# A change to a kernel

A Trainium2 kernel in Tile for eight cores. Each change is traced through the code before it is run; then its result is given, and at the end why.

## The inputs

From the reference program:

~~~python
kernel_name = 'mk_vit_tower_d1_tok_img768_r4_17024e'
~~~

The reference program's inputs, by name, type and shape, before any split over the cores:

~~~text
x: bfloat16 [16, 3, 96, 96]
L0_tok_ln_weight: bfloat16 [3840]
L0_tok_ln_bias: bfloat16 [3840]
L0_tok_proj_weight: bfloat16 [192, 3840]
L0_tok_proj_bias: bfloat16 [192]
L0_attn_w_qkv: bfloat16 [192, 2304]
L0_attn_scale: bfloat16 [12]
L0_attn_w_out: bfloat16 [768, 192]
L0_attn_b_out: bfloat16 [192]
L0_ffn_Ws: bfloat16 [192, 9]
L0_ffn_bs: bfloat16 [9]
L0_ffn_W1: bfloat16 [9, 192, 768]
L0_ffn_b1: bfloat16 [9, 768]
L0_ffn_W2: bfloat16 [9, 768, 192]
L0_ffn_b2: bfloat16 [9, 192]
~~~

## The kernel

This version passes the check below. Lines that stand in the diff are not repeated here, as marked.

~~~python
from concourse import mybir
F32 = mybir.dt.float32
BF = mybir.dt.bfloat16
U32 = mybir.dt.uint32
AF = mybir.ActivationFunctionType
ALU = mybir.AluOpType
AX = mybir.AxisListType
CORES = ("core_a", "core_b", "hbm")
SHIFTS = ((0, 0), (0, -1), (0, 1), (-1, 0), (1, 0))
T = 72
BIG = 1.0e30
def input_shard_spec():
    return {
        "x": (CORES, None, None, None),
        "L0_tok_proj_weight": (CORES, None),
    }
# ... lines 17 to 75 stand in the diff
                            fill=0.0, base=0, channel_multiplier=1)
    dg = sb.tile([100, 2, 36], F32, name="dg")
    nc.gpsimd.memset(dg[:], 0.0)
    for b in range(2):
        p0, p1 = (0, 64) if b == 0 else (64, 100)
        for i, val in enumerate((-BIG, -4.0 * BIG)):
            nc.gpsimd.affine_select(out=dg[p0:p1, i, :], in_=dg[p0:p1, i, :], pattern=[[-1, 36]],
# ... lines 83 to 178 stand in the diff
    ms = sb.tile([T, 2], F32, name="ms")
    nc.vector.tensor_scalar(out=ms[:], in0=pst[0:T, 0:2], scalar1=1.0 / 3840.0, scalar2=None, op0=ALU.mult)
# ... lines 181 to 203 stand in the diff
            nc.tensor.matmul(psa[0:T, 0:192], lhsT=xt[:, 3 * g + c, :],
                             rhs=every[:, :, c * 96 + g * 24:c * 96 + g * 24 + 24],
                             start=(i == 0), stop=(i == 11))
    tt = sb.tile([T, 192], F32, name="tt")
    nc.vector.scalar_tensor_tensor(out=tt[:], in0=s12[:, 0:192], scalar=nmr[:], in1=s12[:, 192:384], op0=ALU.mult, op1=ALU.add)
    h1 = sb.tile([T, 192], F32, name="h1")
    nc.vector.scalar_tensor_tensor(out=h1[:], in0=psa[0:T, 0:192], scalar=r0[:], in1=tt[:], op0=ALU.mult, op1=ALU.add)
    def layernorm_t(h, name, rows):
        bs = sb.tile([T, 6], F32, name=name + "bs")
# ... lines 213 to 272 stand in the diff
                                   op0=ALU.mult, op1=ALU.add)
    m8 = sb.tile([100, 12, 8], F32, name="m8")
    nd2 = sb.tile([100, 12, 36], F32, name="nd2")
    for h in range(12):
        nc.vector.max(m8[:, h, :], nd[:, h, :])
    for h in range(12):
        nc.vector.match_replace(nd2[:, h, :], m8[:, h, :], nd[:, h, :], BIG)
    z = sb.tile([100, 12, 36], F32, name="z")
    nc.vector.scalar_tensor_tensor(out=z[:], in0=nd2[:], scalar=-1.0,
                                   in1=seM[:].unsqueeze(1).to_broadcast([100, 12, 36]), op0=ALU.mult, op1=ALU.add)
    mx = sb.tile([100, 12], F32, name="mx")
    nc.vector.tensor_reduce(mx[:], z[:], axis=AX.X, op=ALU.max)
    z2 = sb.tile([100, 12, 36], F32, name="z2")
    nc.vector.tensor_tensor(out=z2[:], in0=z[:], in1=mx[:].unsqueeze(2).to_broadcast([100, 12, 36]), op=ALU.subtract)
    ex = sb.tile([100, 12, 36], BF, name="ex")
    nc.scalar.activation(ex[:], z2[:], AF.Exp)
    sm = sb.tile([100, 12], F32, name="sm")
    nc.vector.tensor_reduce(sm[:], ex[:], axis=AX.X, op=ALU.add)
    rs = sb.tile([100, 12], F32, name="rs")
    nc.vector.reciprocal(rs[:], sm[:])
# ... lines 293 to 336 stand in the diff
    nc.vector.reciprocal(pr[:], lsum[:])
    gt = sb.tile([T, 9], F32, name="gt")
    nc.vector.tensor_scalar(out=gt[:], in0=iota[:], scalar1=lif[:], scalar2=pr[:], op0=ALU.is_equal, op1=ALU.mult)
# ... lines 340 to 369 stand in the diff
        cc.remote_dma_broadcast_einops(fin[:], res[:], remote_sem=recv, repeat="R p f -> S p R f")
        cc.wait_inc(recv, 16, acquire=[fin[:]])
    nc.sync.dma_start(out=out[:, :, :].rearrange("(r b) n d -> (b n) r d", r=8), in_=fin[:])
~~~

## The check

Each version is built for the chip and then run in the instruction-level simulator with its race detector on. The run must end, and the outputs must be finite and agree with the reference within bounds. A version can fail by a data race, a semaphore race, a deadlock, NaN or inf, wrong values, a read of memory that it has not written, or a refusal by the build. The simulator fills memory that was never written with NaN and refuses most reads of bytes that still belong to an earlier tile. Tile gives a tile its slot at its first write; tiles of one tag take their slots in the order in which the code first writes them, while other ready work may be reordered; a deadlock over slots is found when the kernel is built.

## Change 1, to the kernel above

~~~diff
--- before.py
+++ after.py
@@ -17,59 +17,144 @@
 def kernel(tc, ins, outs):
     nc = tc.nc
     pool = tc.sbuf_pool(name="sbuf", bufs=1)
-    ps1 = tc.psum_pool(name="ps1", bufs=4)
-    ps2 = tc.psum_pool(name="ps2", bufs=2)
-    hpool = tc.sbuf_pool(name="hp", bufs=3)
-    with pool as sb, ps1 as pa, ps2 as pb2, hpool as hp:
-        _body(tc, nc, ins, outs, sb, pa, pb2, hp)
-def _body(tc, nc, ins, outs, sb, pa, pb2, hp):
+    psum = tc.psum_pool(name="psum", bufs=2)
+    hpool = tc.sbuf_pool(name="hp", bufs=4)
+    with pool as sb, psum as pp, hpool as hp:
+        with tc.manual_schedule():
+            _body(tc, nc, ins, outs, sb, pp, hp)
+def _body(tc, nc, ins, outs, sb, pp, hp):
     out = outs[0]
-    def bank(shape, dt, name):
-        return pa.tile(shape, dt, name=name, tag="bank")
-    def bank2(shape, dt, name):
-        return pb2.tile(shape, dt, name=name, tag="bank2")
+    def bank(tag, shape, dt, name):
+        return pp.tile(shape, dt, name=name, tag=tag, bufs={"h": 3, "y": 2, "m": 3}[tag])
     wn = sb.tile([96, 960], BF, name="wn")
     lw = sb.tile([96, 960], BF, name="lw")
     lb = sb.tile([96, 960], BF, name="lb")
-    nc.sync.dma_start(out=wn[:], in_=ins["L0_tok_proj_weight"][:, :].rearrange("d (g j) -> (d g) j", g=4))
+    xa = sb.tile([72, 10, 98], BF, name="xa")
+    wqkv = ins["L0_attn_w_qkv"]
+    wqa = sb.tile([128, 2304], BF, name="wqa")
+    wqb = sb.tile([64, 2304], BF, name="wqb")
     def bc24(v):
         return v[:].rearrange("(g j) -> g j", g=4).unsqueeze(0).to_broadcast([24, 4, 960])
-    nc.scalar.dma_start(out=lw[:], in_=bc24(ins["L0_tok_ln_weight"]))
-    xa = sb.tile([36, 18, 98], BF, name="xa")
-    nc.gpsimd.memset(xa[:, 0:1, :], 0.0)
-    nc.gpsimd.memset(xa[:, 17:18, :], 0.0)
-    nc.gpsimd.memset(xa[:, 1:17, 0:1], 0.0)
-    nc.gpsimd.memset(xa[:, 1:17, 97:98], 0.0)
-    xrows = ins["x"][:, :, :, :].rearrange("b c y x -> (b c y) x")
-    xg = xrows.rearrange("(p u) x -> p u x", u=16)
-    nc.sync.dma_start(out=xa[:, 1:17, 1:97], in_=xg)
-    nc.scalar.dma_start(out=lb[:], in_=bc24(ins["L0_tok_ln_bias"]))
-    nc.sync.dma_start(out=xa[1:36, 0, 1:97], in_=xg[0:35, 15, :])
-    nc.scalar.dma_start(out=xa[0:35, 17, 1:97], in_=xg[1:36, 0, :])
-    nc.scalar.preload_act_table_set("natural_log_exp_and_others")
+    nc.gpsimd.memset(xa[:, :, 0:1], 0.0)
+    nc.gpsimd.memset(xa[:, :, 97:98], 0.0)
+    nc.gpsimd.memset(xa[:, 0, :], 0.0)
+    nc.gpsimd.memset(xa[:, 9, :], 0.0)
+    xg = ins["x"][:, :, :, :].rearrange("b c y x -> (b c y) x").rearrange("(p u) x -> p u x", u=8)
+    nc.sync.dma_start(out=wn[:], in_=ins["L0_tok_proj_weight"][:, :].rearrange("d (g j) -> (d g) j", g=4))
+    nc.sync.dma_start(out=lw[:], in_=bc24(ins["L0_tok_ln_weight"]))
+    nc.sync.dma_start(out=xa[:, 1:9, 1:97], in_=xg)
+    nc.sync.dma_start(out=xa[1:72, 0, 1:97], in_=xg[0:71, 7, :])
+    nc.sync.dma_start(out=xa[0:71, 9, 1:97], in_=xg[1:72, 0, :])
+    nc.sync.dma_start(out=lb[:], in_=bc24(ins["L0_tok_ln_bias"]))
+    nc.sync.dma_start(out=wqa[:], in_=wqkv[0:128, :])
+    wl = sb.tile([96, 168, 15], BF, name="wl")
+    nc.vector.memset(wl[:], 0.0)
+    mine = sb.tile([108, 312], BF, name="mine")
+    nc.vector.memset(mine[:, 288:312], 0.0)
+    edge = sb.tile([72, 2, 6], F32, name="edge")
+    nc.gpsimd.memset(edge[:], 1.0)
+    for i, base in enumerate((0, -11)):
+        nc.gpsimd.affine_select(out=edge[:, i, :], in_=edge[:, i, :], pattern=[[-12, 6]], compare_op=ALU.not_equal,
+                                fill=0.0, base=base, channel_multiplier=1)
+    emask = sb.tile([72, 2], F32, name="emask")
+    nc.vector.tensor_reduce(emask[:], edge[:], axis=AX.X, op=ALU.min)
     ident = sb.tile([128, 128], BF, name="ident")
     nc.gpsimd.memset(ident[:], 1.0)
     nc.gpsimd.affine_select(out=ident[:], in_=ident[:], pattern=[[-1, 128]], compare_op=ALU.is_equal,
                             fill=0.0, base=0, channel_multiplier=1)
-    wl = sb.tile([96, 147, 15], BF, name="wl")
-    nc.vector.memset(wl[:], 0.0)
-    mine = sb.tile([108, 312], BF, name="mine")
-    nc.vector.memset(mine[:, 288:312], 0.0)
-    onesp = sb.tile([1, 147], BF, name="onesp")
+    selg = sb.tile([96, 24], BF, name="selg")
+    with nc.allow_low_precision("0/1 values"):
+        nc.vector.tensor_reduce(selg[:], ident[0:96, 0:96].rearrange("p (d g) -> p d g", g=4), axis=AX.X, op=ALU.add)
+    onesp = sb.tile([1, 168], BF, name="onesp")
     nc.gpsimd.memset(onesp[:], 0.0)
     nc.gpsimd.memset(onesp[:, 37:109].rearrange("p (a b) -> p a b", b=18)[:, :, 1:17], 1.0)
     ones = sb.tile([1, 128], BF, name="ones")
     nc.gpsimd.memset(ones[:], 1.0)
-    edge = sb.tile([36, 2, 6], F32, name="edge")
-    nc.gpsimd.memset(edge[:], 1.0)
-    for i, base in enumerate((0, -5)):
-        nc.gpsimd.affine_select(out=edge[:, i, :], in_=edge[:, i, :], pattern=[[-6, 6]], compare_op=ALU.not_equal,
-                                fill=0.0, base=base, channel_multiplier=1)
-    emask = sb.tile([36, 2], F32, name="emask")
-    nc.vector.tensor_reduce(emask[:], edge[:], axis=AX.X, op=ALU.min)
-    selg = sb.tile([96, 24], BF, name="selg")
-    with nc.allow_low_precision("0/1 values"):
-        nc.vector.tensor_reduce(selg[:], ident[0:96, 0:96].rearrange("p (d g) -> p d g", g=4), axis=AX.X, op=ALU.add)
+    nc.scalar.preload_act_table_set("exp_and_others")
+    def at(dy, dx):
+        o = 1 + (1 - dy) * 18 - dx
+        return slice(o, o + 128)
+    cnt = sb.tile([108, 1], BF, name="cnt")
+    psc = bank("m", [128, 512], F32, "psc")
+    for s, (dy, dx) in enumerate(SHIFTS):
+        nc.tensor.matmul(psc[:, 0:1], lhsT=onesp[:, at(dy, dx)], rhs=ones[:, 0:1],
+                         start=(s == 0), stop=(s == 4))
+    nc.vector.tensor_copy(cnt[:], psc[0:108, 0:1])
+    inner = wl[:, 37:109, :].rearrange("p (a b) c -> p a b c", b=18)[:, :, 1:17, :].rearrange("p a b c -> p a (b c)")
+    nc.vector.tensor_tensor(out=inner,
+                            in0=wn[:].rearrange("p (a b) -> p a b", a=4),
+                            in1=lw[:].rearrange("p (a b) -> p a b", a=4), op=ALU.mult)
+    psg = [bank("h", [128, 512], F32, f"psg{i}") for i in range(2)]
+    def fold(c):
+        o = psg[0][:, c * 96:(c + 1) * 96] if c < 2 else psg[1][:, 0:96]
+        for s, (dy, dx) in enumerate(SHIFTS):
+            nc.tensor.matmul(o, lhsT=wl[:, at(dy, dx), 3 * s + c], rhs=ident[0:96, 0:96],
+                             start=(s == 0), stop=(s == 4))
+    for c in range(3):
+        fold(c)
+    st = sb.tile([96, 2], F32, name="st")
+    stb = sb.tile([96, 2], BF, name="stb")
+    junk = sb.tile([96, 960], BF, name="junk")
+    nc.scalar.activation(junk[:].rearrange("p (a b) -> p a b", a=4), inner,
+                         AF.Identity, accum_out=st[:, 0:1])
+    nc.gpsimd.tensor_scalar(out=xa[:, 0, :], in0=xa[:, 0, :], scalar1=emask[:, 0:1], scalar2=None, op0=ALU.mult)
+    nc.gpsimd.tensor_scalar(out=xa[:, 9, :], in0=xa[:, 9, :], scalar1=emask[:, 1:2], scalar2=None, op0=ALU.mult)
+    xw = sb.tile([72, 6, 180], BF, name="xw")
+    for w in range(6):
+        eng = nc.vector.tensor_copy if w < 4 else nc.gpsimd.tensor_copy
+        eng(xw[:, w, :].rearrange("p (u v) -> p u v", v=18), xa[:, :, 16 * w:16 * w + 18])
+    nc.vector.tensor_copy(mine[:, 0:192].rearrange("p (c g d) -> p c g d", c=2, g=4),
+                          psg[0][0:108, 0:192].rearrange("p (c d g) -> p c g d", c=2, g=4))
+    junk2 = sb.tile([96, 960], BF, name="junk2")
+    nc.vector.tensor_tensor_reduce(junk2[:], wn[:], lb[:], 1.0, 0.0, ALU.mult, ALU.add, accum_out=st[:, 1:2])
+    nc.scalar.copy(mine[:, 192:288].rearrange("p (g d) -> p g d", g=4),
+                   psg[1][0:108, 0:96].rearrange("p (d g) -> p g d", g=4))
+    nc.vector.tensor_copy(stb[:], st[:])
+    psx = [bank("y", [128, 6, 72], BF, f"psx{g}") for g in range(2)]
+    for g in range(2):
+        for w in range(6):
+            nc.tensor.transpose(psx[g][0:108, w, :], xw[:, w, 72 * g:72 * g + 108], ident[0:72, 0:72])
+    pss = bank("m", [128, 512], F32, "pss")
+    nc.tensor.matmul(pss[0:2, 0:24], lhsT=stb[:], rhs=selg[:], start=True, stop=True)
+    nc.vector.tensor_copy(mine[0:2, 288:312], pss[0:2, 0:24])
+    every = sb.tile([108, 8, 312], BF, name="every")
+    with tc.collective(replica_groups=[list(range(8))], shared_outs=[every[:]], sems=1) as cc:
+        (recv,) = cc.sems
+        cc.remote_dma_broadcast_einops(every[:], mine[:], remote_sem=recv, repeat="R p f -> S p R f")
+        cc.wait_inc(recv, 16, acquire=[every[:]])
+    def gate(t):
+        nc.vector.tensor_copy(t, mine[0:1, 0:1])
+    pbias = sb.tile([1, 192], BF, name="pbias")
+    obias = sb.tile([1, 192], BF, name="obias")
+    scq = sb.tile([128, 6], BF, name="scq")
+    wo = sb.tile([128, 6, 192], BF, name="wo")
+    wsa = sb.tile([128, 9], BF, name="wsa")
+    wsb = sb.tile([65, 9], BF, name="wsb")
+    b2 = sb.tile([9, 192], BF, name="b2")
+    gate(pbias[0:1, 0:1])
+    nc.sync.dma_start(out=pbias[:], in_=ins["L0_tok_proj_bias"][:].unsqueeze(0))
+    nc.sync.dma_start(out=wqb[:], in_=wqkv[128:192, :])
+    sce = ins["L0_attn_scale"][:].rearrange("(j e) -> e j", e=2)
+    for e in range(2):
+        nc.sync.dma_start(out=scq[64 * e:64 * e + 64, :], in_=sce[e:e + 1, :].to_broadcast([64, 6]))
+    nc.sync.dma_start(out=wo[:], in_=ins["L0_attn_w_out"][:, :].rearrange("(j p) d -> p j d", p=128))
+    nc.sync.dma_start(out=obias[:], in_=ins["L0_attn_b_out"][:].unsqueeze(0))
+    w1a = [sb.tile([128, 3, 768], BF, name=f"w1a{i}") for i in range(3)]
+    w1b = [sb.tile([65, 3, 768], BF, name=f"w1b{i}") for i in range(3)]
+    w2 = [sb.tile([128, 3, 3, 384], BF, name=f"w2{i}") for i in range(3)]
+    for i in range(3):
+        es = slice(3 * i, 3 * i + 3)
+        nc.sync.dma_start(out=w1a[i][:], in_=ins["L0_ffn_W1"][es, 0:128, :].rearrange("e k f -> k e f"))
+        nc.sync.dma_start(out=w1b[i][0:64], in_=ins["L0_ffn_W1"][es, 128:192, :].rearrange("e k f -> k e f"))
+        nc.sync.dma_start(out=w1b[i][64:65], in_=ins["L0_ffn_b1"][es, :].unsqueeze(0))
+        if i == 0:
+            nc.sync.dma_start(out=wsa[:], in_=ins["L0_ffn_Ws"][0:128, :])
+            nc.sync.dma_start(out=wsb[0:64, :], in_=ins["L0_ffn_Ws"][128:192, :])
+            nc.sync.dma_start(out=wsb[64:65, :], in_=ins["L0_ffn_bs"][:].unsqueeze(0))
+            nc.sync.dma_start(out=b2[:], in_=ins["L0_ffn_b2"][:, :])
+        for k in range(3):
+            nc.sync.dma_start(out=w2[i][:, k], in_=ins["L0_ffn_W2"][3 * i + k, :, :].rearrange(
+                "(a p s) d -> p a (s d)", a=3, s=2))
     sel2 = sb.tile([2, 2, T], BF, name="sel2")
     nc.gpsimd.memset(sel2[:], 1.0)
     nc.gpsimd.affine_select(out=sel2[:], in_=sel2[:], pattern=[[-1, 2], [0, T]], compare_op=ALU.is_equal,
@@ -83,96 +168,21 @@
                                     compare_op=ALU.not_equal, fill=val, base=0, channel_multiplier=1)
     iota = sb.tile([T, 9], F32, name="iota")
     nc.gpsimd.iota(iota[:], pattern=[[1, 9]], base=0, channel_multiplier=0, allow_small_or_imprecise_dtypes=True)
-    def at(dy, dx):
-        o = 1 + (1 - dy) * 18 - dx
-        return slice(o, o + 108)
-    cnt = sb.tile([108, 1], BF, name="cnt")
-    psc = bank([128, 512], F32, "psc")
-    for s, (dy, dx) in enumerate(SHIFTS):
-        nc.tensor.matmul(psc[0:108, 0:1], lhsT=onesp[:, at(dy, dx)], rhs=ones[:, 0:1],
-                         start=(s == 0), stop=(s == 4))
-    nc.vector.tensor_copy(cnt[:], psc[0:108, 0:1])
-    inner = wl[:, 37:109, :].rearrange("p (a b) c -> p a b c", b=18)[:, :, 1:17, :].rearrange("p a b c -> p a (b c)")
-    nc.vector.tensor_tensor(out=inner,
-                            in0=wn[:].rearrange("p (a b) -> p a b", a=4),
-                            in1=lw[:].rearrange("p (a b) -> p a b", a=4), op=ALU.mult)
-    psg = bank([128, 512], F32, "psg")
-    for c in range(3):
-        for s, (dy, dx) in enumerate(SHIFTS):
-            nc.tensor.matmul(psg[0:108, c * 96:(c + 1) * 96],
-                             lhsT=wl[:, at(dy, dx), 3 * s + c],
-                             rhs=ident[0:96, 0:96], start=(s == 0), stop=(s == 4))
-    st = sb.tile([96, 2], F32, name="st")
-    stb = sb.tile([96, 2], BF, name="stb")
-    junk = sb.tile([96, 960], BF, name="junk")
-    nc.scalar.activation(junk[:].rearrange("p (a b) -> p a b", a=4), inner,
-                         AF.Identity, accum_out=st[:, 0:1])
-    junk2 = sb.tile([96, 960], BF, name="junk2")
-    nc.vector.tensor_tensor_reduce(junk2[:], wn[:], lb[:], 1.0, 0.0, ALU.mult, ALU.add, accum_out=st[:, 1:2])
-    nc.vector.tensor_copy(stb[:], st[:])
-    pss = bank([128, 512], F32, "pss")
-    nc.tensor.matmul(pss[0:2, 0:24], lhsT=stb[:], rhs=selg[:], start=True, stop=True)
-    nc.vector.tensor_copy(mine[:, 0:288].rearrange("p (c g d) -> p c g d", c=3, g=4),
-                          psg[0:108, 0:288].rearrange("p (c d g) -> p c g d", c=3, g=4))
-    nc.vector.tensor_copy(mine[0:2, 288:312], pss[0:2, 0:24])
-    every = sb.tile([108, 8, 312], BF, name="every")
-    with tc.collective(replica_groups=[list(range(8))], shared_outs=[every[:]], sems=1) as cc:
-        (recv,) = cc.sems
-        cc.remote_dma_broadcast_einops(every[:], mine[:], remote_sem=recv, repeat="R p f -> S p R f")
-        cc.wait_inc(recv, 16, acquire=[every[:]])
-    wqkv = ins["L0_attn_w_qkv"]
-    wqa = sb.tile([128, 2304], BF, name="wqa")
-    wqb = sb.tile([64, 2304], BF, name="wqb")
-    nc.sync.dma_start(out=wqa[:], in_=wqkv[0:128, :])
-    nc.sync.dma_start(out=wqb[:], in_=wqkv[128:192, :])
-    pbias = sb.tile([1, 192], BF, name="pbias")
-    obias = sb.tile([1, 192], BF, name="obias")
-    nc.scalar.dma_start(out=pbias[:], in_=ins["L0_tok_proj_bias"][:].unsqueeze(0))
-    nc.scalar.dma_start(out=obias[:], in_=ins["L0_attn_b_out"][:].unsqueeze(0))
-    scq = sb.tile([128, 6], BF, name="scq")
-    sce = ins["L0_attn_scale"][:].rearrange("(j e) -> e j", e=2)
-    for e in range(2):
-        nc.scalar.dma_start(out=scq[64 * e:64 * e + 64, :], in_=sce[e:e + 1, :].to_broadcast([64, 6]))
-    wo = sb.tile([128, 6, 192], BF, name="wo")
-    nc.sync.dma_start(out=wo[:], in_=ins["L0_attn_w_out"][:, :].rearrange("(j p) d -> p j d", p=128))
-    wsa = sb.tile([128, 9], BF, name="wsa")
-    wsb = sb.tile([65, 9], BF, name="wsb")
-    b2 = sb.tile([9, 192], BF, name="b2")
-    nc.scalar.dma_start(out=wsa[:], in_=ins["L0_ffn_Ws"][0:128, :])
-    nc.scalar.dma_start(out=wsb[0:64, :], in_=ins["L0_ffn_Ws"][128:192, :])
-    nc.scalar.dma_start(out=wsb[64:65, :], in_=ins["L0_ffn_bs"][:].unsqueeze(0))
-    nc.scalar.dma_start(out=b2[:], in_=ins["L0_ffn_b2"][:, :])
-    w1a = [sb.tile([128, 3, 768], BF, name=f"w1a{i}") for i in range(3)]
-    w1b = [sb.tile([65, 3, 768], BF, name=f"w1b{i}") for i in range(3)]
-    w2 = [sb.tile([128, 3, 6, 192], BF, name=f"w2{i}") for i in range(3)]
-    for i in range(3):
-        es = slice(3 * i, 3 * i + 3)
-        nc.sync.dma_start(out=w1a[i][:], in_=ins["L0_ffn_W1"][es, 0:128, :].rearrange("e k f -> k e f"))
-        nc.sync.dma_start(out=w1b[i][0:64], in_=ins["L0_ffn_W1"][es, 128:192, :].rearrange("e k f -> k e f"))
-        nc.sync.dma_start(out=w1b[i][64:65], in_=ins["L0_ffn_b1"][es, :].unsqueeze(0))
-        nc.sync.dma_start(out=w2[i][:], in_=ins["L0_ffn_W2"][es, :, :].rearrange("e (p c) d -> p e c d", c=6))
-    nc.vector.tensor_scalar(out=xa[:, 0, :], in0=xa[:, 0, :], scalar1=emask[:, 0:1], scalar2=None, op0=ALU.mult)
-    nc.vector.tensor_scalar(out=xa[:, 17, :], in0=xa[:, 17, :], scalar1=emask[:, 1:2], scalar2=None, op0=ALU.mult)
-    psx = bank([128, 4, 6, 36], BF, "psx")
-    xw = sb.tile([36, 6, 324], BF, name="xw")
-    for w in range(6):
-        eng = nc.vector.tensor_copy if w < 4 else nc.scalar.copy
-        eng(xw[:, w, :].rearrange("p (u v) -> p u v", v=18), xa[:, :, 16 * w:16 * w + 18])
-    for w in range(6):
-        for g in range(4):
-            nc.tensor.transpose(psx[0:108, g, w, :], xw[:, w, 72 * g:72 * g + 108], ident[0:36, 0:36])
+    ebase = sb.tile([T, 9], F32, name="ebase")
+    nc.gpsimd.memset(ebase[:], 2.718281828459045)
+    ones65 = sb.tile([65, T], BF, name="ones65")
+    nc.gpsimd.memset(ones65[64:65, :], 1.0)
     xt = sb.tile([108, 12, T], BF, name="xt")
-    for g in range(4):
+    for gp in range(2):
         for b in range(2):
-            o = xt[:, 3 * g:3 * g + 3, 36 * b:36 * b + 36].rearrange("p c (h w) -> p c h w", w=6)
-            i = psx[0:108, g, :, 18 * b:18 * b + 18].rearrange("p w (c h) -> p c h w", c=3)
-            if b == 0:
-                nc.vector.tensor_copy(o, i)
-            else:
-                nc.scalar.copy(o, i)
+            for g2, eng in ((0, nc.vector.tensor_copy), (1, nc.scalar.copy)):
+                g = 2 * gp + g2
+                o = xt[:, 3 * g:3 * g + 3, 36 * b:36 * b + 36].rearrange("p c (h w) -> p c h w", w=6)
+                i = psx[g2][0:108, :, 36 * b:36 * b + 36].rearrange("p w (c h q) -> p q c h w", c=3, q=2)[:, gp]
+                eng(o, i)
     xq = sb.tile([108, 12, T], BF, name="xq")
     nc.vector.tensor_tensor(out=xq[:], in0=xt[:], in1=xt[:], op=ALU.mult)
-    pst = bank([128, 512], F32, "pst")
+    pst = bank("m", [128, 512], F32, "pst")
     for k, src in enumerate((xt, xq)):
         for i in range(12):
             nc.tensor.matmul(pst[0:T, k:k + 1], lhsT=src[:, i, :], rhs=cnt[:], start=(i == 0), stop=(i == 11))
@@ -181,23 +191,21 @@
     m2 = sb.tile([T, 1], F32, name="m2")
     nc.vector.tensor_tensor(out=m2[:], in0=ms[:, 0:1], in1=ms[:, 0:1], op=ALU.mult)
     v0 = sb.tile([T, 1], F32, name="v0")
-    nc.vector.scalar_tensor_tensor(out=v0[:], in0=ms[:, 1:2], scalar=1e-5, in1=m2[:], op0=ALU.add, op1=ALU.subtract)
+    nc.vector.tensor_tensor(out=v0[:], in0=ms[:, 1:2], in1=m2[:], op=ALU.subtract)
     def rstd_of(var, name):
-        ln = sb.tile([T, 1], F32, name=name + "l")
         r = sb.tile([T, 1], F32, name=name)
-        nc.scalar.activation(ln[:], var, AF.Ln)
-        nc.scalar.activation(r[:], ln[:], AF.Exp, scale=-0.5)
+        nc.gpsimd.tensor_scalar(out=r[:], in0=var, scalar1=1e-5, scalar2=-0.5, op0=ALU.add, op1=ALU.pow)
         return r
     r0 = rstd_of(v0[:], "r0")
     nmr = sb.tile([T, 1], F32, name="nmr")
     nc.vector.scalar_tensor_tensor(out=nmr[:], in0=ms[:, 0:1], scalar=-1.0, in1=r0[:], op0=ALU.mult, op1=ALU.mult)
-    pss2 = bank([128, 512], F32, "pss2")
+    pss2 = bank("m", [128, 512], F32, "pss2")
     nc.tensor.matmul(pss2[0:T, 0:192], lhsT=sel2[:, 0, :], rhs=every[0:2, :, 288:312], start=True, stop=True)
     nc.tensor.matmul(pss2[0:T, 192:384], lhsT=sel2[:, 1, :], rhs=every[0:2, :, 288:312], start=True, stop=False)
     nc.tensor.matmul(pss2[0:T, 192:384], lhsT=ones[:, 0:T], rhs=pbias[:], start=False, stop=True)
     s12 = sb.tile([T, 384], F32, name="s12")
     nc.scalar.copy(s12[:], pss2[0:T, 0:384])
-    psa = bank([128, 512], F32, "psa")
+    psa = bank("h", [128, 512], F32, "psa")
     for c in range(3):
         for g in range(4):
             i = c * 4 + g
@@ -213,60 +221,60 @@
         mv = sb.tile([T, 2], F32, name=name + "mv")
         nc.vector.bn_stats(bs[:], h[:])
         nc.vector.bn_aggr(mv[:], bs[:])
-        ve = sb.tile([T, 1], F32, name=name + "ve")
-        nc.vector.tensor_scalar(out=ve[:], in0=mv[:, 1:2], scalar1=1e-5, scalar2=None, op0=ALU.add)
-        r = rstd_of(ve[:], name + "r")
+        r = rstd_of(mv[:, 1:2], name + "r")
         xl = sb.tile([T, 192], BF, name=name + "xl")
         nc.vector.tensor_scalar(out=xl[:], in0=h[:], scalar1=mv[:, 0:1], scalar2=r[:], op0=ALU.subtract, op1=ALU.mult)
-        pt = bank([128, 2, 128], BF, name + "pt")
-        nc.tensor.transpose(pt[:, 0, 0:T], xl[:, 0:128], ident[0:T, 0:T])
-        nc.tensor.transpose(pt[0:64, 1, 0:T], xl[:, 128:192], ident[0:T, 0:T])
+        pt0 = bank("m", [128, 128], BF, name + "pt0")
+        pt1 = bank("m", [128, 128], BF, name + "pt1")
+        nc.tensor.transpose(pt0[:, 0:T], xl[:, 0:128], ident[0:T, 0:T])
+        nc.tensor.transpose(pt1[0:64, 0:T], xl[:, 128:192], ident[0:T, 0:T])
         ta = sb.tile([128, T], BF, name=name + "ta")
-        tb = sb.tile([rows, T], BF, name=name + "tb")
-        nc.vector.tensor_copy(ta[:], pt[:, 0, 0:T])
-        nc.scalar.copy(tb[0:64, :], pt[0:64, 1, 0:T])
-        if rows > 64:
-            nc.gpsimd.memset(tb[64:65, :], 1.0)
+        tb = sb.tile([64, T], BF, name=name + "tb") if rows == 64 else ones65
+        nc.vector.tensor_copy(ta[:], pt0[:, 0:T])
+        nc.scalar.copy(tb[0:64, :], pt1[0:64, 0:T])
         return ta, tb
     xa1, xb1 = layernorm_t(h1, "ln1", 64)
-    psq = bank2([128, 2, 512], F32, "psq")
-    for qk in range(2):
-        for j in range(6):
-            cols = slice(768 * qk + 128 * j, 768 * qk + 128 * j + 128)
-            o = psq[:, qk, 72 * j:72 * j + 72]
-            nc.tensor.matmul(o, lhsT=wqa[:, cols], rhs=xa1[:], start=True, stop=False)
-            nc.tensor.matmul(o, lhsT=wqb[:, cols], rhs=xb1[:], start=False, stop=True)
+    psq = [bank("h", [128, 512], F32, f"psq{i}") for i in range(2)]
+    for (w, xx, k) in ((wqa, xa1, 0), (wqb, xb1, 1)):
+        for qk in range(2):
+            for j in range(6):
+                cols = slice(768 * qk + 128 * j, 768 * qk + 128 * j + 128)
+                o = psq[qk][:, 72 * j:72 * j + 72]
+                nc.tensor.matmul(o, lhsT=w[:, cols], rhs=xx[:], start=(k == 0), stop=(k == 1))
     qt = sb.tile([128, 6, T], BF, name="qt")
     kt = sb.tile([128, 6, T], BF, name="kt")
-    nc.vector.tensor_tensor(out=qt[:], in0=psq[:, 0, 0:432].rearrange("p (j t) -> p j t", j=6),
+    nc.vector.tensor_tensor(out=qt[:], in0=psq[0][:, 0:432].rearrange("p (j t) -> p j t", j=6),
                             in1=scq[:].unsqueeze(2).to_broadcast([128, 6, T]), op=ALU.mult)
-    nc.scalar.copy(kt[:], psq[:, 1, 0:432].rearrange("p (j t) -> p j t", j=6))
-    psd = bank2([128, 2, 512], F32, "psd")
-    for j in range(6):
-        for b in range(2):
-            for e in range(2):
+    nc.scalar.copy(kt[:], psq[1][:, 0:432].rearrange("p (j t) -> p j t", j=6))
+    psd = [bank("y", [128, 512], F32, f"psd{e}") for e in range(2)]
+    for e in range(2):
+        for j in range(6):
+            for b in range(2):
                 m = 64 if b == 0 else 36
-                nc.tensor.matmul(psd[64 * b:64 * b + m, e, 36 * j:36 * j + 36],
+                nc.tensor.matmul(psd[e][64 * b:64 * b + m, 36 * j:36 * j + 36],
                                  lhsT=qt[64 * e:64 * e + 64, j, 36 * b:36 * b + m],
                                  rhs=kt[64 * e:64 * e + 64, j, 36 * b:36 * b + 36], start=True, stop=True)
-    pse = bank([128, 512], F32, "pse")
+    pse = bank("m", [128, 512], F32, "pse")
     for b in range(2):
         m = 64 if b == 0 else 36
         for j in range(6):
             nc.tensor.matmul(pse[64 * b:64 * b + m, 0:36], lhsT=qt[:, j, 36 * b:36 * b + m],
                              rhs=kt[:, j, 36 * b:36 * b + 36], start=(j == 0), stop=(j == 5))
     vt = sb.tile([36, 2, 768], BF, name="vt")
+    psv = [bank(t, [128, 512], F32, f"psv{i}") for i, t in enumerate("hhhm")]
+    for (w, xx, k) in ((wqa, xa1, 0), (wqb, xb1, 1)):
+        for b in range(2):
+            for hf in range(2):
+                cols = slice(1536 + 384 * hf, 1536 + 384 * hf + 384)
+                nc.tensor.matmul(psv[2 * b + hf][0:36, 0:384], lhsT=xx[:, 36 * b:36 * b + 36], rhs=w[:, cols],
+                                 start=(k == 0), stop=(k == 1))
     for b in range(2):
         for hf in range(2):
-            cols = slice(1536 + 384 * hf, 1536 + 384 * hf + 384)
-            psv = bank([128, 512], F32, "psv")
-            nc.tensor.matmul(psv[0:36, 0:384], lhsT=xa1[:, 36 * b:36 * b + 36], rhs=wqa[:, cols], start=True, stop=False)
-            nc.tensor.matmul(psv[0:36, 0:384], lhsT=xb1[:, 36 * b:36 * b + 36], rhs=wqb[:, cols], start=False, stop=True)
-            nc.scalar.copy(vt[:, b, 384 * hf:384 * hf + 384], psv[0:36, 0:384])
+            nc.scalar.copy(vt[:, b, 384 * hf:384 * hf + 384], psv[2 * b + hf][0:36, 0:384])
     nd = sb.tile([100, 12, 36], F32, name="nd")
     for e in range(2):
         nc.vector.scalar_tensor_tensor(
-            out=nd[:, 6 * e:6 * e + 6, :], in0=psd[0:100, e, 0:216].rearrange("p (j t) -> p j t", j=6), scalar=-1.0,
+            out=nd[:, 6 * e:6 * e + 6, :], in0=psd[e][0:100, 0:216].rearrange("p (j t) -> p j t", j=6), scalar=-1.0,
             in1=dg[:, 0, :].unsqueeze(1).to_broadcast([100, 6, 36]), op0=ALU.mult, op1=ALU.add)
     seM = sb.tile([100, 36], F32, name="seM")
     nc.vector.scalar_tensor_tensor(out=seM[:], in0=pse[0:100, 0:36], scalar=1.0 / 12.0, in1=dg[:, 1, :],
@@ -293,44 +301,60 @@
     at = sb.tile([100, 12, 36], BF, name="at")
     nc.vector.tensor_tensor(out=at[:], in0=ex[:], in1=rs[:].unsqueeze(2).to_broadcast([100, 12, 36]), op=ALU.mult)
     att = sb.tile([36, 12, 100], BF, name="att")
+    pstt = [bank("y", [36, 6, 100], BF, f"pstt{hf}") for hf in range(2)]
     for hf in range(2):
-        pstt = bank([36, 6, 100], BF, "pstt")
         for j in range(6):
-            nc.tensor.transpose(pstt[:, j, :], at[:, 6 * hf + j, :], ident[0:100, 0:100])
-        if hf == 0:
-            nc.vector.tensor_copy(att[:, 0:6, :], pstt[:])
-        else:
-            nc.scalar.copy(att[:, 6:12, :], pstt[:])
-    psav = bank([128, 6, T], F32, "psav")
-    for e in range(2):
-        for j in range(6):
-            for b in range(2):
-                h = 2 * j + e
-                nc.tensor.matmul(psav[64 * e:64 * e + 64, j, 36 * b:36 * b + 36], lhsT=vt[:, b, 64 * h:64 * h + 64],
-                                 rhs=att[:, 6 * e + j, 64 * b:64 * b + 36], start=True, stop=True)
+            nc.tensor.transpose(pstt[hf][:, j, :], at[:, 6 * hf + j, :], ident[0:100, 0:100])
+    nc.vector.tensor_copy(att[:, 0:6, :], pstt[0][:])
+    nc.scalar.copy(att[:, 6:12, :], pstt[1][:])
+    psav = [bank("m", [128, 3, T], F32, f"psav{i}") for i in range(2)]
+    for i in range(2):
+        for e in range(2):
+            for j in range(3 * i, 3 * i + 3):
+                for b in range(2):
+                    h = 2 * j + e
+                    nc.tensor.matmul(psav[i][64 * e:64 * e + 64, j - 3 * i, 36 * b:36 * b + 36],
+                                     lhsT=vt[:, b, 64 * h:64 * h + 64],
+                                     rhs=att[:, 6 * e + j, 64 * b:64 * b + 36], start=True, stop=True)
     avt = sb.tile([128, 6, T], BF, name="avt")
-    nc.vector.tensor_copy(avt[:, 0:3], psav[:, 0:3])
-    nc.scalar.copy(avt[:, 3:6], psav[:, 3:6])
-    pso = bank([128, 512], F32, "pso")
+    nc.vector.tensor_copy(avt[:, 0:3], psav[0][:])
+    nc.scalar.copy(avt[:, 3:6], psav[1][:])
+    pso = bank("y", [128, 512], F32, "pso")
     nc.tensor.matmul(pso[0:T, 0:192], lhsT=ones[:, 0:T], rhs=obias[:], start=True, stop=False)
     for j in range(6):
         nc.tensor.matmul(pso[0:T, 0:192], lhsT=avt[:, j, :], rhs=wo[:, j, :], start=False, stop=(j == 5))
     h2 = sb.tile([T, 192], F32, name="h2")
     nc.vector.tensor_tensor(out=h2[:], in0=h1[:], in1=pso[0:T, 0:192], op=ALU.add)
+    nc.scalar.preload_act_table_set("gelu_and_others")
     xa2, xb2 = layernorm_t(h2, "ln2", 65)
-    psr = bank([128, 512], F32, "psr")
+    psr = bank("m", [128, 512], F32, "psr")
     nc.tensor.matmul(psr[0:T, 0:9], lhsT=xa2[:], rhs=wsa[:], start=True, stop=False)
     nc.tensor.matmul(psr[0:T, 0:9], lhsT=xb2[:], rhs=wsb[:], start=False, stop=True)
+    hts = {}
+    def up(e):
+        i, k = divmod(e, 3)
+        psh = bank("h", [128, 6, T], F32, "psh")
+        for c in range(6):
+            a, s = divmod(c, 2)
+            cols = slice(256 * a + s, 256 * a + 256, 2)
+            nc.tensor.matmul(psh[:, c, :], lhsT=w1a[i][:, k, cols], rhs=xa2[:], start=True, stop=False)
+            nc.tensor.matmul(psh[:, c, :], lhsT=w1b[i][:, k, cols], rhs=xb2[:], start=False, stop=True)
+        ht = hp.tile([128, 6, T], BF, name="ht")
+        nc.scalar.activation(ht[:], psh[:], AF.Gelu)
+        hts[e] = ht
+    up(0)
+    up(1)
     lg = sb.tile([T, 9], F32, name="lg")
     nc.vector.tensor_copy(lg[:], psr[0:T, 0:9])
     lm = sb.tile([T, 8], F32, name="lm")
     li = sb.tile([T, 8], U32, name="li")
     nc.vector.max_with_indices(lm[:], li[:], lg[:])
-    nlm = sb.tile([T, 1], F32, name="nlm")
-    nc.vector.tensor_scalar(out=nlm[:], in0=lm[:, 0:1], scalar1=-1.0, scalar2=None, op0=ALU.mult)
+    nlg = sb.tile([T, 9], F32, name="nlg")
+    nc.vector.tensor_scalar(out=nlg[:], in0=lg[:], scalar1=lm[:, 0:1], scalar2=None, op0=ALU.subtract)
     le = sb.tile([T, 9], F32, name="le")
+    nc.gpsimd.tensor_tensor(out=le[:], in0=ebase[:], in1=nlg[:], op=ALU.pow)
     lsum = sb.tile([T, 1], F32, name="lsum")
-    nc.scalar.activation(le[:], lg[:], AF.Exp, bias=nlm[:], accum_out=lsum[:])
+    nc.vector.tensor_reduce(lsum[:], le[:], axis=AX.X, op=ALU.add)
     lif = sb.tile([T, 1], F32, name="lif")
     nc.vector.tensor_copy(lif[:], li[:, 0:1])
     pr = sb.tile([T, 1], F32, name="pr")
@@ -340,30 +364,32 @@
     nc.vector.tensor_scalar(out=gt[:, 0:1], in0=gt[:, 0:1], scalar1=pr[:], scalar2=1.0, op0=ALU.subtract, op1=ALU.add)
     gtb = sb.tile([T, 9], BF, name="gtb")
     nc.vector.tensor_copy(gtb[:], gt[:])
-    psgt = bank([128, 128], BF, "psgt")
+    acc = sb.tile([T, 192], F32, name="acc")
+    res = sb.tile([T, 192], BF, name="res")
+    def down(e):
+        i, k = divmod(e, 3)
+        psy = bank("y", [128, 512], F32, "psy")
+        for c in range(6):
+            a, s = divmod(c, 2)
+            nc.tensor.matmul(psy[0:T, 0:192], lhsT=hts[e][:, c, :], rhs=w2[i][:, k, a, 192 * s:192 * s + 192],
+                             start=(c == 0), stop=(c == 5))
+        nc.vector.scalar_tensor_tensor(out=(acc if e < 8 else res)[:], in0=psy[0:T, 0:192],
+                                       scalar=gt[:, e:e + 1], in1=(acc if e else h2)[:], op0=ALU.mult, op1=ALU.add)
+    down(0)
+    up(2)
+    psgt = bank("m", [128, 128], BF, "psgt")
     nc.tensor.transpose(psgt[0:9, 0:T], gtb[:], ident[0:T, 0:T])
     gtt = sb.tile([9, T], BF, name="gtt")
     nc.vector.tensor_copy(gtt[:], psgt[0:9, 0:T])
-    psb = bank([128, 512], F32, "psb")
+    down(1)
+    up(3)
+    psb = bank("m", [128, 512], F32, "psb")
     nc.tensor.matmul(psb[0:T, 0:192], lhsT=gtt[:], rhs=b2[:], start=True, stop=True)
-    acc = sb.tile([T, 192], F32, name="acc")
-    nc.vector.tensor_tensor(out=acc[:], in0=h2[:], in1=psb[0:T, 0:192], op=ALU.add)
-    res = sb.tile([T, 192], BF, name="res")
-    for ex_i in range(9):
-        i, k = divmod(ex_i, 3)
-        psh = bank([128, 6, T], F32, "psh")
-        wa = w1a[i][:, k, :].rearrange("q (p c) -> q c p", c=6)
-        wb = w1b[i][:, k, :].rearrange("q (p c) -> q c p", c=6)
-        for c in range(6):
-            nc.tensor.matmul(psh[:, c, :], lhsT=wa[:, c, :], rhs=xa2[:], start=True, stop=False)
-            nc.tensor.matmul(psh[:, c, :], lhsT=wb[:, c, :], rhs=xb2[:], start=False, stop=True)
-        ht = hp.tile([128, 6, T], BF, name="ht")
-        nc.scalar.activation(ht[:], psh[:], AF.Gelu)
-        psy = bank([128, 512], F32, "psy")
-        for c in range(6):
-            nc.tensor.matmul(psy[0:T, 0:192], lhsT=ht[:, c, :], rhs=w2[i][:, k, c, :], start=(c == 0), stop=(c == 5))
-        nc.vector.scalar_tensor_tensor(out=(acc if ex_i < 8 else res)[:], in0=psy[0:T, 0:192],
-                                       scalar=gt[:, ex_i:ex_i + 1], in1=acc[:], op0=ALU.mult, op1=ALU.add)
+    nc.vector.tensor_tensor(out=acc[:], in0=acc[:], in1=psb[0:T, 0:192], op=ALU.add)
+    for e in range(2, 9):
+        down(e)
+        if e + 2 < 9:
+            up(e + 2)
     fin = sb.tile([T, 8, 192], BF, name="fin")
     with tc.collective(replica_groups=[list(range(8))], shared_outs=[fin[:]], sems=1) as cc:
         (recv,) = cc.sems
~~~

### Trace

1. The hunks in order.
 - Top hunk, pools: one PSUM pool with tags h (3), y (2), m (3); `hp` goes to 4; `tc.manual_schedule()` is added.
 - Top hunk, input: `xa` becomes [72,10,98], loads move to `nc.sync`, and edge masks use step 12.
 - Top hunk, fold: `wl` and `onesp` widen to 168, `at` gives 128 columns, `psg` becomes two banks. `xw`/`psx` move before the collective.
 - Top hunk, after the collective: `gate` on `pbias`, weight loads, new `w2` layout.
 - Second hunk: `ebase`, `ones65`, and the `xt` copies from two `psx` tiles.
 - Third hunk: `rstd_of` by `ALU.pow` on GpSimd.
 - Fourth hunk: `pt0`/`pt1`; `psq`, `psd`, `psv` as lists of banks, with the contraction half outermost for `psq` and `psv`.
 - Fifth hunk: `pstt`, `psav` split; gelu set preloaded; `up` and router softmax by pow.
 - Sixth hunk: `down`, with `up`/`down` interleaved.

2. PSUM space. 3 + 2 + 3 = 8 banks. The largest tiles are [128,512] F32 = 2048 B, and `psh` [128,6,72] F32 is 1728 B. Eight banks exist, so it fits exactly.

3. Can a slot wait on a reader written later in program order?
 - Tag h runs psg0, psg1, psa, psq0, psq1, psv0, psv1, psv2, psh0... psv1 needs psq0, read by the `qt` multiply. psv2 needs psq1, read by `nc.scalar.copy(kt[:], ...)`. Both readers precede it. psh(3) needs psh(0), read by its Gelu inside `up(0)`.
 - Tag m runs psc, pss, pst, pss2, pt0, pt1, pse, psv3, psav0, psav1, pt0, pt1, psr, psgt, psb. psv3 needs pt0 (read into `ta`), psav1 needs pse (read into `seM`), and psr needs psav1 (read into `avt`).
 - Tag y runs psx0, psx1, psd0, psd1, pstt0, pstt1, pso, psy(0..8). Each predecessor two back is read before.
 - `ht`: `up(4)` is written after `down(2)` and needs ht0, which `down(0)` read. At the end `up(8)` needs ht4, read by `down(4)`.
 No cycle is found.

4. Input halo. `xa` partition p holds 8 image rows, so p = 36b + 12c + 2h + q. `affine_select` zeroes p − 12i = 0 and p − 11 − 12i = 0, which are the first and last blocks of each 96-row plane. Row 0 of partition 0 and row 9 of partition 71 receive no DMA, but the memsets of `xa[:, 0, :]` and `xa[:, 9, :]` wrote them. Columns 0 and 97 are also set, so no unwritten byte reaches `xw`.

5. Transposes. `xw[:, w, 72 * g:72 * g + 108]` ends at 180 for g = 1, the tile's width. Each output is 72 bf16 = 144 B at w·144, word-aligned and even, as the Trainium skill asks of narrow transposes. Reading `(c h q)` with 3·6·2 = 36 and picking q = gp gives group 2·gp + g2, which matches `g = 2 * gp + g2`. Correct.

6. Fold. The largest `at` start is 1 + 2·18 = 37, ending at 165 ≤ 168. `psg[0]` holds c = 0 and c = 1, and `psg[1]` holds c = 2. Within a bank, c = 0 finishes its five shifts before c = 1 starts, so clearing the bits does no harm: no matmul adds to c = 0 afterwards. Columns 0:288 of `mine` are filled by two copies, and 288:312 by the memset plus the `pss` copy.

7. `gate` writes one element of `pbias`, then the sync DMA overwrites it. That is a write-after-write inside one Tile tile, which Tile orders. `mine` is only read there, alongside the remote send's read.

8. `w2`: row 256a + 2p + s goes to partition p, block a, columns 192s onwards. `slice(256 * a + s, 256 * a + 256, 2)` selects 256a + s + 2p for 128 values of p. Both sides agree. `ones65` row 64 is set to 1.0 and rows 0:64 come from `nc.scalar.copy(tb[0:64, :], ...)`, so `xb2` is 65 rows, all written.

9. GpSimd pow. Operands `v0`, `mv`, `ebase`, `nlg` are all SBUF, so the PSUM ban is not touched. (var + 1e-5)^−0.5 is the same quantity as before, and e^(lg − max) replaces the Exp. The Trainium skill does not say which ALU operations GpSimd takes; nothing printed shows a refusal.

10. `psq`. The old loop ran wqa (start) and wqb (stop) back to back for each region. The new one is `for (w, xx, k) in ((wqa, xa1, 0), (wqb, xb1, 1))` outermost, with `o = psq[qk][:, 72 * j:72 * j + 72]` and `start=(k == 0)`. Question: does each region still hold its first half when the second arrives?
 - k = 0, qk = 0, j = 0: start clears the bits of bank psq[0] over all four quadrants, writes columns 0:72, and sets their bits.
 - j = 1: start clears the whole bank's bits again, including 0:72, and sets 72:144.
 - j = 5: after it, only columns 360:432 have bits set. The data of all six regions is still there.
 - qk = 1 leaves psq[1] in the same state.
 - k = 1, qk = 0, j = 0: no start, and the bits of 0:72 are clear, so it overwrites. Columns 0:72 now hold only the wqb product, from 64 of 192 input features. The same holds for j = 1 to 4. Only j = 5 adds.
 The Trainium skill's PSUM page states this exact case: two groups open in one bank and quadrant cannot both use `first_mm`; the earlier group's next matmul overwrites its partial sum and no error is raised. The output spans all 128 partitions, so no quadrant escapes. In-order matmuls on TensorE make this the same on every schedule.

11. Does `psv` share the fault? It uses the same outer k, but `psv[2 * b + hf]` gives each group its own bank (h, h, h, m). One start falls in each bank, so the second half adds. This closes for `psv`, and it has no counterpart for `psq`, where six groups share a bank.

12. Remaining places.
 - `psd[e]` has single-matmul groups, and row tiles e = 0 and 1 are in different banks.
 - `psav[i]` also has single-matmul groups, and its row tile does not change.
 - `psh` runs start and stop back to back per c.
 - `psy` and `pso` are one group each, and `psr` closes at its second matmul.
 - `acc` is first written by `down(0)` with `in1` = `h2`, and `psb` is added after `down(1)`, so the sum is complete at `down(8)` into `res`.

13. Consequence. `qt` and `kt` are finite but lack two thirds of the contraction for ten of the twelve heads. Dots, the mean `pse`, the eight entries removed by `max`/`match_replace`, and the softmax all change, and routing after `h2` may flip. Nothing yields NaN or an unwritten read. The one doubt is how strongly attention weighs in the output against the bounds, which are not printed. By the PSUM page the `psq` overwrite happens on a chip on every schedule, and it ranks alone, so the forecast is wrong values.

Verdict before the run: it gives wrong values (chance of passing: 14 in 100).

### Result

The version was refused by the build.

~~~text
AssertionError: tensor_scalar on nc.gpsimd: op0=add and op1=pow must each be one of bypass, add, subtract, mult, max, min, is_equal, is_gt, is_ge, is_le, is_lt, the Pool engine's TENSOR_SCALAR op set (neuron-cc: NCC_IXCG966 "Instruction engine check failed (Pool)"; a bit-vector op pair is a Vector-engine-only form there, NCC_IBIR766). not_equal and the bit-vector ops run on nc.vector.tensor_scalar; divide, pow, mod and abs_max on neither engine's tensor_scalar
~~~

## Trying a fix

The message refuses `nc.gpsimd.tensor_scalar` with op0=add and op1=pow: its list for that engine lacks pow, and pow is allowed on neither engine's `tensor_scalar`. The change rewrote `rstd_of` as `(var + 1e-5)` to -0.5 in one such instruction; `r0` meets it first, and both layer norms call the same helper. A repair has to supply the add and the power without pow in a `tensor_scalar`. Splitting inside `rstd_of` mends all three callers: a vector add, then a GpSimd `tensor_tensor` pow, the form `le` already uses, against a [T, 1] tile of -0.5. This keeps Ln and its table out. Behind the refusal stands the overwrite of step 10; each `psq` region must finish both halves before the next start in its bank.

~~~diff
--- before.py
+++ after.py
@@ -193,7 +193,11 @@
     v0 = sb.tile([T, 1], F32, name="v0")
     nc.vector.tensor_tensor(out=v0[:], in0=ms[:, 1:2], in1=m2[:], op=ALU.subtract)
+    nhalf = sb.tile([T, 1], F32, name="nhalf")
+    nc.gpsimd.memset(nhalf[:], -0.5)
     def rstd_of(var, name):
+        ve = sb.tile([T, 1], F32, name=name + "e")
+        nc.vector.tensor_scalar(out=ve[:], in0=var, scalar1=1e-5, scalar2=None, op0=ALU.add)
         r = sb.tile([T, 1], F32, name=name)
-        nc.gpsimd.tensor_scalar(out=r[:], in0=var, scalar1=1e-5, scalar2=-0.5, op0=ALU.add, op1=ALU.pow)
+        nc.gpsimd.tensor_tensor(out=r[:], in0=ve[:], in1=nhalf[:], op=ALU.pow)
         return r
     r0 = rstd_of(v0[:], "r0")
@@ -236,9 +240,9 @@
     xa1, xb1 = layernorm_t(h1, "ln1", 64)
     psq = [bank("h", [128, 512], F32, f"psq{i}") for i in range(2)]
-    for (w, xx, k) in ((wqa, xa1, 0), (wqb, xb1, 1)):
-        for qk in range(2):
-            for j in range(6):
-                cols = slice(768 * qk + 128 * j, 768 * qk + 128 * j + 128)
-                o = psq[qk][:, 72 * j:72 * j + 72]
+    for qk in range(2):
+        for j in range(6):
+            cols = slice(768 * qk + 128 * j, 768 * qk + 128 * j + 128)
+            o = psq[qk][:, 72 * j:72 * j + 72]
+            for (w, xx, k) in ((wqa, xa1, 0), (wqb, xb1, 1)):
                 nc.tensor.matmul(o, lhsT=w[:, cols], rhs=xx[:], start=(k == 0), stop=(k == 1))
     qt = sb.tile([128, 6, T], BF, name="qt")
~~~

No `tensor_scalar` carries pow any more, and each `psq` region adds its second half before another start clears the bank. The new tiles hold 4 bytes per partition each, all are written before use, and their operands are in SBUF. The main risk is that GpSimd `tensor_tensor` refuses pow too, which would stop `le` as well; a smaller one is a fault in the manual schedule that the refusal hid. Passing is more likely than not. Chance of passing: 72 in 100.

The patched version passed the check.

The run confirms that the build takes a vector add followed by a GpSimd `tensor_tensor` pow, and that the patched version passes; it was not run on a chip. The patch cures the refusal and gives up the fused instruction. The `psq` hunk, which no run tested alone, gives up the outermost contraction half. One start per bank, at its first matmul, would also keep both halves and leave the contraction half outermost.

## Why change 1 failed

The message supplies the deciding rule: a GpSimd `tensor_scalar` takes only operations from a fixed set, and the power is outside it. Before the change, `rstd_of` formed the value with `AF.Ln` and `AF.Exp` activations on ScalarE, so the rule never applied.

For `psq` the rule is the Trainium skill's, on its PSUM page: a start clears the written-bits of the whole bank in the quadrants it writes, and a later matmul without start overwrites where the bit is clear. The old loop was protected because it finished each region before the next start. Left alone, this second fault would likely have given wrong values on a chip; no run shows it by itself.

On a chip. The build refuses this version, so no program exists and nothing reaches a chip.

The trace in hindsight. Step 9 went wrong. It checked that the operands lie in SBUF and that the formula is unchanged, then closed on "nothing printed shows a refusal". It also treated two instruction forms as one: pow as second operation of a `tensor_scalar`, and pow in the `le` `tensor_tensor`. Only the first is refused; the patched version builds with the second. This operation, in this form and on this engine, was new in the change and deserved an open verdict.

Steps 10 and 11 stand by the PSUM rule, and the patched version has no such overwrite, though no run isolated it. Step 13 ranked it alone and first, but a build refusal precedes any value. Its "ten of the twelve heads" is right: five of six pairs, two heads each.

To carry over. When a change moves arithmetic to another engine or another instruction form, check each operation against the engine and the instruction form that carry it, since `tensor_scalar` refused the pow that `tensor_tensor` accepted here. Leave the verdict open where nothing at hand shows that the form takes the operation on that engine.
